# A change to a kernel

A Trainium2 kernel in raw Bass. Each change is traced through the code before it is run; then its result is given, and at the end why.

## The inputs

From the reference program:

~~~python
kernel_name = 'mk_conv_seq_d2_conv_nchw384_r2_5b8438'
~~~

The reference program's inputs, by name, type and shape:

~~~text
x: float32 [16, 192, 56, 56]
L0_conv_pw_w: float32 [192, 192]
L0_conv_pw_g: float32 [192]
L0_conv_pw_b: float32 [192]
L0_conv_pw_m: float32 [192]
L0_conv_pw_v: float32 [192]
L0_conv_dwk_w: float32 [192, 1, 13, 13]
L0_conv_dwk_g: float32 [192]
L0_conv_dwk_b: float32 [192]
L0_conv_dwk_m: float32 [192]
L0_conv_dwk_v: float32 [192]
L0_conv_dw1_w: float32 [192]
L0_conv_dw1_g: float32 [192]
L0_conv_dw1_b: float32 [192]
L0_conv_dw1_m: float32 [192]
L0_conv_dw1_v: float32 [192]
L1_conv_ln1_g: float32 [192]
L1_conv_ln1_b: float32 [192]
L1_conv_ln2_g: float32 [192]
L1_conv_ln2_b: float32 [192]
L1_conv_gamma1: float32 [192]
L1_conv_gamma2: float32 [192]
L1_conv_att_alpha: float32 [4]
L1_conv_att_w1: float32 [192, 1, 1, 1]
L1_conv_att_w3: float32 [192, 1, 3, 3]
L1_conv_att_w5: float32 [192, 1, 5, 5]
L1_conv_att_wk: float32 [192, 192]
L1_conv_att_wv: float32 [192, 192]
L1_conv_att_wr: float32 [192, 192]
L1_conv_att_wo: float32 [192, 192]
L1_conv_sp_decay: float32 [2, 192]
L1_conv_sp_first: float32 [2, 192]
L1_conv_ffn_alpha: float32 [4]
L1_conv_ffn_w1: float32 [192, 1, 1, 1]
L1_conv_ffn_w3: float32 [192, 1, 3, 3]
L1_conv_ffn_w5: float32 [192, 1, 5, 5]
L1_conv_ffn_wk: float32 [768, 192]
L1_conv_ffn_wv: float32 [192, 768]
L1_conv_ffn_wr: float32 [192, 192]
~~~

## The kernel

This version passes the check below. Parts that the changes do not touch are left out, as marked.

~~~python
from contextlib import ExitStack
import concourse.bass as bass
from concourse import mybir
F32 = mybir.dt.float32
F32R = mybir.dt.float32r
ALU = mybir.AluOpType
ACT = mybir.ActivationFunctionType
AX_X = mybir.AxisListType.X
C = 192
W = 56
HW = W * W
CT = 96
KT = C // CT
HID = 4 * C
HT = HID // 128
G = 8
NG = C // G
PJ = W // 2
K13, K5, K3 = 13, 5, 3
PITCH = 62
PXC = 2 * W
PXP = PITCH + W
JC = 4
NCH = PJ // JC
TC = JC * PXC
NQ = NCH
UNITS = 2 * NQ
ROWS_AT = [3, 5, 6, 8, 9, 11, 12]
RESIDUAL_AT = [5, 7, 8, 10, 11, 12, 13]
RING = 4
QT = HW // NQ
QW = W // NQ
LN_EPS = 1e-5
BN_EPS = 1e-5
NEG = -1e30
VEC = ["pw_v", "dwk_v", "dw1_v", "pw_g", "dwk_g", "dw1_g", "pw_b", "dwk_b", "dw1_b",
       "pw_m", "dwk_m", "dw1_m", "dw1_w", "ln1_g", "ln1_b", "ln2_g", "ln2_b", "gamma1", "gamma2",
       "dec0", "dec1", "first0", "first1"]
NV = len(VEC)
V = {n: i for i, n in enumerate(VEC)}
def band(k):
    dmax = (k // 2 + 1) // 2
    centre = 2 * PITCH * dmax + PXP - 1
    return dmax, centre, 2 * centre + 2, 2 * PITCH * 2 * dmax + PXP
def free(ap, pattern, offset=0):
    return bass.AP(ap.tensor, ap.offset + offset, [list(ap.ap[0])] + pattern)
def dram(t, offset, pattern):
    return bass.AP(t.tensor, offset, pattern)
def taps_view(ap, k, centre):
    return free(ap, [[PITCH, k], [1, k]], centre - (k // 2) * (PITCH + 1))
def rounded(ap):
    return ap.bitcast(F32R)
def split_matmul(pe, bank, w, x, start, stop):
    (w_hi, w_lo), (x_hi, x_lo) = ([rounded(p) for p in t] for t in (w, x))
    pe.matmul(bank, w_hi, x_hi, start=start, stop=False)
    pe.matmul(bank, w_hi, x_lo, start=False, stop=False)
    return pe.matmul(bank, w_lo, x_hi, start=False, stop=stop)
class Mem:
    def __init__(self, nc, ctx):
        self.nc, self.ctx = nc, ctx
    def sb(self, name, shape, dt=F32):
        return self.ctx.enter_context(self.nc.sbuf_tensor(name, shape, dt))
    def ps(self, name, shape=(128, 512)):
        return self.ctx.enter_context(self.nc.psum_tensor(name, list(shape), F32))
    def sem(self, name):
        return self.ctx.enter_context(self.nc.semaphore(name))
def pair_batch(t, B, b, offset=None):
    row = B * G * PJ
    return dram(t, b * G * PJ if offset is None else offset, [[row, PXC], [PXC * row, NG], [1, G * PJ]])
def pair_group(t, B, g):
    row = B * G * PJ
    return dram(t, g * PXC * row, [[row, PXC], [1, row]])
def band_blocks(ap, count):
    return free(ap, [[PITCH, count], [1, W]])
def blocks(ap):
    return ap.rearrange("p (n w) -> p n w", w=W)
def load_band_rows(eng, wt, f_d, at, length, cols, signal):
    for r, (lo, hi) in enumerate(((PITCH, cols), (0, cols - W))):
        eng.dma_start(wt[r * W:(r + 1) * W, :, lo:hi],
                      dram(f_d, at + (PITCH * r + lo), [[1, W], [length, G], [1, hi - lo]])).then_inc(signal, 16)
def by_group(t):
    return t[:, :, :].rearrange("p (g c) j -> p g (c j)", g=NG)
def prepare(nc, ins, keep, wpw, shift_pw, f13_d, f5a_d, f5f_d, sa_d, sf_d, bias_d):
    with ExitStack() as ctx:
        m = Mem(nc, ctx)
# ... lines 86 to 111 left out
        step = m.sem("prep_steps")
# ... lines 113 to 142 left out
        def _(dve):
            done = [0]
            def link(ins_):
                done[0] += 1
                ins_.then_inc(step, 1)
                dve.wait_ge(step, done[0])
            link(dve.memset(f13[:, :, :], 0.0))
            link(dve.memset(f5[:, :, :, :], 0.0))
# ... lines 151 to 154 left out
            dve.scalar_tensor_tensor(uw[:, :, :], rates[:, :, 2:4], 1.0 / HW,
                                     keep.decay[:, :, :], ALU.mult, ALU.add).then_inc(var_ready, 1)
            dve.wait_ge(root, 2)
            link(dve.reciprocal(sd[:, :, :], sd[:, :, :]))
# ... lines 159 to 207 left out
        def _(act):
# ... lines 209 to 211 left out
            act.wait_ge(var_ready, 3)
            act.activation(keep.bonus[:, :, :], uw[:, :, :], ACT.Exp).then_inc(expo, 1)
            act.wait_ge(step, folds[0])
            act.dma_start(f13_d.rearrange("(k p) n -> p k n", p=CT), f13[:, :, :]).then_inc(stored, 16)
# ... lines 216 to 221 left out
def pointwise(nc, B, x, wpw, shift_pw, xpw_d):
    with ExitStack() as ctx:
# ... lines 224 to 226 left out
        NB = 7
# ... lines 228 to 232 left out
        PAIRS = PJ // 2
        block = ctx.enter_context(nc.Block())
        def load(sp, b, u):
            sp.dma_start(xin[u][:, :, :], dram(x, b * C * HW, [[HW, CT], [CT * HW, KT], [1, HW]])
                         ).then_inc(loaded[u], 16)
        @block.sync
        def _(sp):
            load(sp, 0, 0)
            load(sp, 1, 1)
            with sp.Fori(0, B // 2 - 1) as i:
                for u in range(2):
                    sp.wait_ge(ps_ready, (i * 2 + u + 1) * PAIRS)
                    load(sp, i * 2 + (u + 2), u)
        @block.tensor
        def _(pe):
            with pe.Fori(0, B // 2) as i:
                for u in range(2):
                    pe.wait_ge(loaded[u], i * 16 + 16)
                    for jp in range(PAIRS):
                        pe.wait_ge(ps_free, i * (2 * PAIRS) + (u * PAIRS + jp + 1))
                        bank = ps[jp % NB]
                        for q in range(2):
                            j = 2 * jp + q
                            for k in range(KT):
                                mm = pe.matmul(bank[0:PXC, q * C:(q + 1) * C],
                                               xin[u][:, k, j * PXC:(j + 1) * PXC], wpw[:, k, :],
                                               start=(k == 0), stop=(k == KT - 1))
                        mm.then_inc(ps_ready, 1)
        @block.vector
        def _(dve):
            dve.sem_inc(ps_free, NB)
            with dve.Fori(0, B // 2) as i:
                for u in range(2):
                    dve.wait_ge(stored[u], i * 16 + 16)
                    for jp in range(PAIRS):
                        dve.wait_ge(ps_ready, i * (2 * PAIRS) + (u * PAIRS + jp + 1))
                        dve.tensor_tensor(
                            xp[u][:, :, 2 * jp:2 * jp + 2],
                            ps[jp % NB][0:PXC, 0:2 * C].rearrange("p (q c) -> p c q", q=2),
                            free(shift_pw[0:PXC, :], [[1, C], [0, 2]]), ALU.add).then_inc(ps_free, 1)
        @block.scalar
        def _(act):
            for u in range(2):
                act.sem_inc(stored[u], 16)
            with act.Fori(0, B // 2) as i:
                for u in range(2):
                    act.wait_ge(ps_free, i * (2 * PAIRS) + ((u + 1) * PAIRS + NB))
                    act.dma_start(pair_batch(xpw_d, B, i * 2 + u),
                                  by_group(xp[u])
                                  ).then_inc(stored[u], 16)
            for u in range(2):
                act.wait_ge(stored[u], 16 * (B // 2 + 1))
def depthwise(nc, B, name, src, k, f_d, dst, bias_d, stats):
    dmax, centre, length, cols = band(k)
    BLOCKS = 2 * (2 * dmax + 1)
    N = B * PJ
    assert N <= 512
    with ExitStack() as ctx:
# ... lines 291 to 295 left out
        SLOTS = 4
# ... lines 297 to 317 left out
        BASE = 2 * G
        def channel(i, n):
            group = n // G
            return group % 2, n % G, i * (2 * G) + (n + 1), i + (group // 2 + 1)
        @block.sync
        def _(sp):
            def place(g):
                return [g * (PXC * B * G * PJ), g * G, g * (G * length)]
            def load_input(at, u):
                sp.dma_start(raw[u][:, :, :, :].rearrange("p b c j -> p (b c j)"),
                             dram(src, at[0], [[B * G * PJ, PXC], [1, B * G * PJ]])).then_inc(in_loaded[u], 16)
            def load_bias(at, u):
                sp.dma_start(col[u][:, :], dram(bias_d, at[1], [[0, PXC], [1, G]])).then_inc(in_loaded[u], 16)
            def load_bands(at, u):
                load_band_rows(sp, wt[u], f_d, at[2], length, cols, w_loaded[u])
# ... lines 333 to 348 left out
        def _(pe):
            pe.sem_inc(conv_done, BASE)
            with pe.Fori(0, NG // 2) as i:
                for n in range(2 * G):
# ... lines 353 to 357 left out
                    for d in order:
                        lo, hi = max(0, -d), min(PJ, PJ - d)
                        at = PXC * (dmax - d)
                        mm = split_matmul(pe, ps[cc][0:PXC, lo * B:hi * B],
                                          [x[:, at:at + PXC] for x in wp[n % SLOTS]],
                                          [flat(x)[:, (lo + d) * B:(hi + d) * B] for x in zp[n % SLOTS]],
                                          d == 0, d == order[-1])
                    mm.then_inc(conv_done, 1)
        @block.gpsimd
        def _(pool):
# ... lines 368 to 382 left out
        def _(dve):
            s1, s2 = [by_image(s[:, :]) for s in stats]
            dve.memset(s1, 0.0).then_inc(cleared, 1)
            dve.memset(s2, 0.0).then_inc(cleared, 1)
            dve.wait_ge(cleared, 2)
            dve.sem_inc(summed, G + 1)
            dve.sem_inc(squared, G + 1)
            dve.sem_inc(squares_summed, 1)
            with dve.Fori(0, NG // 2) as i:
                for n in range(2 * G):
# ... lines 393 to 399 left out
                    dve.wait_ge(squared, number + (G + 1))
                    dve.tensor_add(s2, s2, sq[:, :, :]).then_inc(squares_summed, 1)
        @block.scalar
        def _(act):
# ... lines 404 to 406 left out
            def round_parts(i, n):
                u, cc, number, loads = channel(i, n)
                act.wait_ge(conv_done, i * (2 * G) + (n + 1 + BASE - SLOTS))
                if cc == 0:
                    act.wait_ge(w_loaded[u], loads * 32)
                    act.wait_ge(in_loaded[u], loads * 32)
                act.activation(rounded(blocks(wp[n % SLOTS][0][:, :])), band_blocks(wt[u][:, cc, :], BLOCKS), ACT.Copy
                               ).then_inc(rounded_done, 1)
                act.activation(rounded(zp[n % SLOTS][0][:, :, :]), by_pair(raw[u][:, :, cc, :]), ACT.Copy
                               ).then_inc(rounded_done, 1)
            def groups(i, last):
                for n in range(2 * G):
                    u, cc, _, _ = channel(i, n)
                    if n + AHEAD < 2 * G or not last:
                        round_parts(i, n + AHEAD)
                    if cc == 0:
                        act.wait_ge(stored[u], i * 16 + 16)
                        act.wait_ge(squared, i * (2 * G) + (G * u + 1))
                        act.wait_ge(summed, i * (2 * G) + (G * u + 1))
                    act.wait_ge(conv_done, i * (2 * G) + (BASE + n + 1))
                    act.activation(out[u][:, :, cc, :], ps[cc][0:PXC, 0:N].rearrange("p (j b) -> p b j", b=B), ACT.Gelu,
                                   bias=col[u][:, cc:cc + 1]).then_inc(ps_free, 1)
                    if cc == G - 1:
                        act.wait_ge(ps_free, i * (2 * G) + (G * (u + 2)))
                        act.dma_start(pair_group(dst, B, i * 2 + u),
                                      out[u][:, :, :, :].rearrange("p b c j -> p (b c j)")).then_inc(stored[u], 16)
            AHEAD = 3
# ... lines 434 to 440 left out
def omni(nc, B, name, src, f_d, s_d, ones, dst, rs, ms):
    dmax, _, length, cols = band(K5)
    BLOCKS = 2 * (2 * dmax + 1)
    N = B * PJ
    ROWS = PXC + 1
    assert N <= 512
    with ExitStack() as ctx:
# ... lines 448 to 452 left out
        SLOTS = 4
        wp = [[m.sb(f"{name}_band{s}_part{n}", [ROWS, BLOCKS * W]) for n in range(2)] for s in range(SLOTS)]
        zp = [[m.sb(f"{name}_in{s}_part{n}", [ROWS, B, 1 + PJ + 1]) for n in range(2)] for s in range(SLOTS)]
        NB = 4
# ... lines 457 to 475 left out
        H = G // 2
        BASE = 2 * G
        W_LOADS, IN_LOADS = 48, 16
# ... lines 479 to 481 left out
        def channel(i, n):
            group = n // G
            return group % 2, n % G, i * (2 * G) + (n + 1), i + (group // 2 + 1)
        @block.sync
        def _(sp):
            def place(g):
                return [g * (PXC * B * G * PJ), g * (G * length), g * (G * cols)]
            def load_input(at, u):
                sp.dma_start(raw[u][:, :, :, :].rearrange("p b c j -> p (b c j)"),
                             dram(src, at[0], [[B * G * PJ, PXC], [1, B * G * PJ]])).then_inc(in_loaded[u], 16)
            def load_bands(at, u):
                load_band_rows(sp, wt[u], f_d, at[1], length, cols, w_loaded[u])
                sp.dma_start(wt[u][PXC:ROWS, :, :], dram(s_d, at[2], [[G * cols, 1], [cols, G], [1, cols]])
                             ).then_inc(w_loaded[u], 16)
# ... lines 496 to 511 left out
        def _(pe):
            pe.sem_inc(conv_done, BASE)
            with pe.Fori(0, NG // 2) as i:
                for n in range(2 * G):
# ... lines 516 to 520 left out
                    for d in order:
                        at = PXC * (dmax + d)
                        mm = split_matmul(pe, by_image(ps[n % NB][0:PXC, 0:N]),
                                          [x[:, at:at + PXC] for x in wp[n % SLOTS]],
                                          [x[:, :, 1 + d:1 + d + PJ] for x in zp[n % SLOTS]],
                                          d == 0, d == order[-1])
                    mm.then_inc(conv_done, 1)
        @block.gpsimd
        def _(pool):
# ... lines 530 to 548 left out
            def scale(i, g, half):
                u, _, number, loads = channel(i, g * G)
                part = slice(half * H, (half + 1) * H)
                if half == 0:
                    dve.wait_ge(in_loaded[u], loads * IN_LOADS)
                    dve.wait_ge(conv_done, number + (G - 1))
                dve.tensor_mul(z[u][0:PXC, :, part, :], raw[u][:, :, part, :], of_table(rs_ps)).then_inc(scaled, 1)
            def centre_(i, g, half):
                v = z[g % 2][0:PXC, :, half * H:(half + 1) * H, :]
                dve.wait_ge(scaled, i * 4 + (2 * g + half + 1))
                dve.tensor_sub(v, v, of_table(ms_ps)).then_inc(centred, 1)
            def rest_of_band(i, n):
                u, cc, number, _ = channel(i, n)
                p = wp[n % SLOTS]
                dve.wait_ge(band_high, number)
                dve.tensor_tensor(rounded(blocks(p[1][:, :])), band_blocks(wt[u][:, cc, :], BLOCKS), blocks(p[0][:, :]),
                                  ALU.subtract).then_inc(band_split, 1)
            def groups(i, last):
                for n in range(2 * G):
                    cc = n % G
                    rest_of_band(i, n)
                    if cc >= H and (n // G == 0 or not last):
                        (scale, centre_)[(cc - H) // 2](i, n // G + 1, cc % 2)
# ... lines 572 to 578 left out
        def _(act):
# ... lines 580 to 584 left out
            def round_parts(i, n):
                u, cc, number, loads = channel(i, n)
                act.wait_ge(conv_done, i * (2 * G) + (n + 1 + BASE - SLOTS))
                if cc == 0:
                    act.wait_ge(w_loaded[u], loads * W_LOADS)
                act.activation(rounded(blocks(wp[n % SLOTS][0][:, :])), band_blocks(wt[u][:, cc, :], BLOCKS), ACT.Copy
                               ).then_inc(band_high, 1)
                act.wait_ge(centred, i * 4 + (2 * (n // G) + cc // H + 1))
                act.activation(rounded(inner(zp[n % SLOTS][0])), z[u][:, :, cc, :], ACT.Copy
                               ).then_inc(in_high, 1)
            def groups(i, last):
                for n in range(2 * G):
                    u, cc, _, _ = channel(i, n)
                    if n + AHEAD < 2 * G or not last:
                        round_parts(i, n + AHEAD)
                    if cc == 0:
                        act.wait_ge(stored[u], i * 16 + 16)
                    act.wait_ge(conv_done, i * (2 * G) + (BASE + n + 1))
                    act.activation(out[u][:, :, cc, :], by_image(ps[n % NB][0:PXC, 0:N]), ACT.Copy
                                   ).then_inc(ps_free, 1)
                    if cc == G - 1:
                        act.wait_ge(ps_free, i * (2 * G) + (G * (u + 1) + NB))
                        act.dma_start(pair_group(dst, B, i * 2 + u),
                                      out[u][:, :, :, :].rearrange("p b c j -> p (b c j)")).then_inc(stored[u], 16)
            AHEAD = 3
# ... lines 610 to 614 left out
            for u in range(2):
                act.wait_ge(stored[u], 16 * (NG // 2 + 1))
def norm_scales(nc, name, s1, s2, s1_d=None, s2_d=None, kept_d=None):
    with ExitStack() as ctx:
        m = Mem(nc, ctx)
# ... lines 620 to 625 left out
        step = m.sem(f"{name}_steps")
        block = ctx.enter_context(nc.Block())
        @block.sync
        def _(sp):
            if s1_d is not None:
                sp.dma_start(s1[:, :], s1_d).then_inc(loaded, 16)
                sp.dma_start(s2[:, :], s2_d).then_inc(loaded, 16)
            if kept_d is not None:
                sp.dma_start(kept_d, s1[:, :]).then_inc(kept, 16)
                sp.wait_ge(kept, 16)
        @block.vector
        def _(dve):
# ... lines 638 to 645 left out
            dve.wait_ge(step, 3)
            dve.tensor_scalar(s2[:, :], s2[:, :], 0.0, LN_EPS, ALU.max, ALU.add).then_inc(var_ready, 1)
            dve.wait_ge(root, 1)
            dve.reciprocal(s2[:, :], s2[:, :]).then_inc(step, 1)
            dve.wait_ge(step, 4)
            if kept_d is not None:
                dve.wait_ge(kept, 16)
            dve.tensor_mul(s1[:, :], mean[:, :], s2[:, :]).then_inc(step, 1)
        @block.scalar
        def _(act):
            act.wait_ge(var_ready, 1)
            act.activation(s2[:, :], s2[:, :], ACT.Sqrt).then_inc(root, 1)
def turned(bank, rows):
    return free(bank[0:rows, :], [[PXC, JC], [-1, PXC]], PXC - 1)
def by_pixel(ap):
    return ap.rearrange("p (j r w) -> p j r w", j=JC, r=2)
def attention(nc, B, keep, mix_d, y_d, sy_d, tok_d, s1_d, s2_d):
    LOW, END = 128, C - 128
    TILES = 3 * (B // 2)
    XR = NCH + 2
    CY = C + 1
    with ExitStack() as ctx:
# ... lines 668 to 670 left out
        Y = m.sb("residual_pairs", [PXC, CY, PJ])
# ... lines 672 to 676 left out
        s2 = m.sb("tok_square_sum", [PXC, PJ])
        junk = m.sb("tok_squares", [PXC, C])
        zu_ps = [m.ps(f"proj_ps{i}") for i in range(2)]
        o_ps = [m.ps(f"out_ps{i}") for i in range(2)]
        x_loaded = m.sem("mix_low_loaded")
        ends_loaded = m.sem("mix_ends_loaded")
        y_loaded = m.sem("residual_loaded")
# ... lines 684 to 688 left out
        out_ps_ready = m.sem("attention_out_in_psum")
        tok_done = m.sem("tok_done")
        sq_done = m.sem("tok_squared")
        stored = m.sem("tok_stored")
        O = [m.sb(f"run_max{u}", [128, 1 + QT]) for u in range(RING)]
        AX = [m.sb(f"decay_exponent{u}", [128, QT]) for u in range(2)]
        A = [m.ps(f"decay_factor{u}") for u in range(2)]
        E = [m.sb(f"input_factor{u}", [128, QT]) for u in range(RING)]
        EV = [m.sb(f"input_times_v{u}", [128, QT]) for u in range(2)]
        PQ = m.ps("sums_state", (128, 2, 512))
        Q, P = PQ[:, 0, 0:QT], PQ[:, 1, 0:QT]
# ... lines 700 to 717 left out
        block = ctx.enter_context(nc.Block())
        def need(eng, sem, value):
            if value > 0:
                eng.wait_ge(sem, value)
        columns_at = [p for p in range(UNITS) if p not in ROWS_AT]
        class Unit:
            def __init__(self, n, step, rows, q, position):
                self.n, self.step, self.rows, self.q, self.position = n, step, rows, q, position
                self.tile = step if rows else step - 1
                self.slot, self.way = n % RING, 0 if rows else 1
                part = 1 if self.tile % 3 == 1 else 0
                self.bonus = keep.bonus[:, part, self.way:self.way + 1]
                self.decay = keep.decay[:, part, self.way:self.way + 1]
                self.decay_ps = decay_ps[:, 2 * part + self.way:2 * part + self.way + 1]
            def count(self, before=0):
                return self.n + 1 - before
        steps, line = [], []
        for step in range(TILES + 1):
# ... lines 736 to 745 left out
        def near(unit, distance):
            n = unit.n + distance
            return line[n] if 0 <= n < len(line) else None
        def turns(step):
            return (2, 1, 0)[step % 3]
        entry = {}
        for step in range(TILES):
# ... lines 753 to 759 left out
        def bank(e):
            return zu_ps[e % 2]
        def low_slot(image, t):
            return (NCH * image + t) % XR
        def finished(step):
            pair, kind = divmod(step - 3, 3)
            return 2 * pair + kind if step >= 3 and kind < 2 else None
        def group_at(step, position):
            if step == TILES:
                return position - 1 if position > 0 else None
            return RESIDUAL_AT.index(position) if position in RESIDUAL_AT else None
        def part_of(t, unit):
            if unit.rows:
                return t[:, unit.tile % 2, unit.q * QT:(unit.q + 1) * QT].rearrange("p (a b) -> p a b", b=W)
            by_column = t[:, unit.tile % 2, :].rearrange("p (r w) -> p w r", r=W)
            return by_column[:, unit.q * QW:(unit.q + 1) * QW, :]
        def grid(t):
            return t[:, 0:QT].rearrange("p (a b) -> p a b", b=W)
        @block.sync
        def _(sp):
            row = B * G * PJ
            LG, EG = LOW // G, END // G
            def groups(t, b, first, count):
                return dram(t, b * G * PJ + first * PXC * row, [[row, PXC], [PXC * row, count], [1, G * PJ]])
            def in_groups(t, count):
                return t.rearrange("p (g c) j -> p g (c j)", g=count)
            def load_low(image):
                sp.dma_start(in_groups(X0[:, :, :], LG), groups(mix_d, image, 0, LG)).then_inc(x_loaded, 16)
            def load_ends(pair):
                for n in range(2):
                    sp.dma_start(in_groups(X2[:, n * END:(n + 1) * END, :], EG), groups(mix_d, 2 * pair + n, LG, EG)
                                 ).then_inc(ends_loaded, 16)
            def load_y(image):
                sp.dma_start(in_groups(Y[:, 0:C, :], NG), groups(y_d, image, 0, NG)).then_inc(y_loaded, 16)
                sp.dma_start(Y[:, C, :], dram(sy_d, image * PJ, [[B * PJ, PXC], [1, PJ]])).then_inc(y_loaded, 16)
            def store(image):
                sp.wait_ge(sq_done, PJ * (image + 1))
                sp.dma_start(groups(tok_d, image, 0, NG), in_groups(Y[:, 0:C, :], NG)).then_inc(stored, 16)
                for d, t in ((s1_d, Y[:, C, :]), (s2_d, s2[:, :])):
                    sp.dma_start(dram(d, image * PJ, [[B * PJ, PXC], [1, PJ]]), t).then_inc(stored, 16)
                sp.wait_ge(stored, 48 * (image + 1))
                if image + 1 < B:
                    load_y(image + 1)
            load_low(0)
            load_ends(0)
            load_y(0)
            for step in range(TILES + 2):
                pair, kind = divmod(step, 3)
                if step < TILES and kind < 2 and 2 * pair + kind + 1 < B:
                    sp.wait_ge(bank_ready, entry["turn", step, NCH - 1, turns(step) - 1] + 1)
                    load_low(2 * pair + kind + 1)
                    if kind == 0 and 2 * pair + 2 < B:
                        load_ends(pair + 1)
                if finished(step) is not None:
                    store(finished(step))
        @block.tensor
        def _(pe):
            def turn(step, t):
                for half in range(turns(step)):
                    e = entry["turn", step, t, half]
                    need(pe, bank_read, e - 1)
                    for jj in range(JC):
                        tr = pe.transpose(bank(e)[:, jj * PXC:(jj + 1) * PXC], (X0, X2)[half][:, :, JC * t + jj],
                                          keep.ident[0:PXC, 0:PXC])
                    tr.then_inc(bank_ready, 1)
            def project(step, t):
                pair, kind = divmod(step, 3)
                low = [x_low[:, low_slot(2 * pair + n, t), :] for n in range(2)]
                for o in range(3):
                    e = entry["project", step, t, o]
                    need(pe, bank_read, e - 1)
                    to = bank(e)
                    if kind == 1:
                        for n in range(2):
                            pe.matmul(to[n * END:(n + 1) * END, 0:TC], keep.w_low[:, o, LOW:C], low[n],
                                      start=True, stop=False)
                    else:
                        pe.matmul(to[:, 0:TC], keep.w_low[:, o, 0:LOW], low[kind // 2], start=True, stop=False)
                    part = (0, 2, 1)[kind]
                    pe.matmul(to[:, 0:TC], keep.w_end[:, o, part * 128:(part + 1) * 128], x_end[:, t, :],
                              start=False, stop=True).then_inc(bank_ready, 1)
            def project_out(image, group):
                pair, n = divmod(image, 2)
                att = [rS[:, tile % 4, :] for tile in (3 * pair + 2 * n, 3 * pair + 1)]
                if group == 0:
                    pe.wait_ge(g_done, 3 * pair + 2 + n)
                for jp in (2 * group, 2 * group + 1):
                    need(pe, tok_done, image * (PJ // 2) + jp - 1)
                    for q in range(2):
                        j = 2 * jp + q
                        to = o_ps[jp % 2][0:PXC, q * CY:(q + 1) * CY]
                        pe.matmul(to, att[0][:, PXC * j:PXC * (j + 1)], keep.wo[:, 0, :], start=True, stop=False)
                        mm = pe.matmul(to, att[1][:, PXC * j:PXC * (j + 1)], keep.wo[:, 1 + n, :],
                                       start=False, stop=True)
                    mm.then_inc(out_ps_ready, 1)
            for step in range(TILES + 2):
                done = finished(step)
                if step < TILES:
                    pair, kind = divmod(step, 3)
                    if kind < 2:
                        pe.wait_ge(x_loaded, 16 * (2 * pair + kind + 1))
                    if kind == 0:
                        pe.wait_ge(ends_loaded, 32 * (pair + 1))
                    for t in range(2):
                        turn(step, t)
                    for t in range(NCH):
                        project(step, t)
                        if t + 2 < NCH:
                            turn(step, t + 2)
                        if t > 1 and done is not None:
                            project_out(done, t - 2)
                    if done is not None:
                        project_out(done, NCH - 2)
                        project_out(done, NCH - 1)
                elif done is not None:
                    for group in range(NCH):
                        project_out(done, group)
        @block.scalar
        def _(act):
            def mix(step, t, half):
                if t >= NCH or half >= turns(step):
                    return
                e = entry["turn", step, t, half]
                pair, kind = divmod(step, 3)
                to = (x_low[:, low_slot(2 * pair + kind, t), :], x_end[:, t, :])[half]
                act.wait_ge(bank_ready, e + 1)
                act.activation(to, turned(bank(e), 128), ACT.Copy).then_inc(bank_read, 1)
            def evacuate(step, t, o):
                if t == 0 and o == 0:
                    need(act, g_done, step - 1)
                e = entry["project", step, t, o]
                act.wait_ge(bank_ready, e + 1)
                to = (kS[:, step % 2, :], vS[:, step % 2, :], rS[:, step % 4, :])[o]
                act.activation(to[:, TC * t:TC * (t + 1)], bank(e)[:, 0:TC], ACT.Copy).then_inc(bank_read, 1)
            def receptance(step):
                act.wait_ge(bank_read, entry["project", step, NCH - 1, 2] + 1)
                act.activation(rS[:, step % 4, :], rS[:, step % 4, :], ACT.Sigmoid).then_inc(sr_done, 1)
                act.preload_act_table_set("natural_log_exp_and_others")
            def input_factor(unit):
                act.wait_ge(e_arg, unit.count())
                act.activation(E[unit.slot][:, :], E[unit.slot][:, :], ACT.Exp).then_inc(e_exp, 1)
            def decay_factor(unit):
                act.wait_ge(a_arg, unit.count())
                need(act, p_done, unit.count(2))
                act.activation(A[unit.slot % 2][:, 0:QT], AX[unit.slot % 2][:, :], ACT.Exp, bias=unit.decay
                               ).then_inc(a_exp, 1)
            def log(unit):
                e = E[unit.slot][:, :]
                act.wait_ge(d_done, unit.count())
                act.activation(e, e, ACT.Ln).then_inc(ln_done, 1)
            def invert(unit):
                e = E[unit.slot][:, :]
                act.wait_ge(ln_done, unit.count())
                act.activation(e, e, ACT.Exp, scale=-1.0).then_inc(rec_done, 1)
            def column_k(unit):
                if unit is None or unit.rows:
                    return
                if unit.q == 0:
                    act.wait_ge(bank_read, entry["project", unit.tile, NCH - 1, 0] + 1)
                need(act, wkv_done, unit.count(RING))
                act.activation(grid(E[unit.slot]), part_of(kS, unit), ACT.Copy).then_inc(kt_done, 1)
            def squares(image, group):
                for j in range(JC * group, JC * (group + 1)):
                    act.wait_ge(tok_done, image * (PJ // 2) + j // 2 + 1)
                    need(act, sq_done, image * PJ + j)
                    act.activation(junk[:, :], Y[:, 0:C, j], ACT.Square, accum_out=s2[:, j:j + 1]
                                   ).then_inc(sq_done, 1)
            for step in range(TILES + 1):
                done = finished(step)
                rows = step < TILES
                if rows:
                    for half in range(2):
                        mix(step, 0, half)
                if step == 0:
                    for half in range(2):
                        mix(step, 1, half)
                    for t in range(2):
                        for o in range(3):
                            evacuate(step, t, o)
                        for half in range(2):
                            mix(step, t + 2, half)
                    input_factor(line[0])
                    decay_factor(line[0])
                for unit in steps[step]:
                    after, second = near(unit, 1), near(unit, 2)
                    t = second.q if second is not None and second.rows and second.step == step else None
                    column_k(second)
                    if t is not None:
                        evacuate(step, t, 0)
                    if after is not None:
                        input_factor(after)
                    if t is not None:
                        evacuate(step, t, 1)
                    if after is not None:
                        decay_factor(after)
                    if t is not None:
                        evacuate(step, t, 2)
                    log(unit)
                    if t is not None:
                        mix(step, t + 2, 0)
                    invert(unit)
                    if t is not None:
                        mix(step, t + 2, 1)
                    if rows and step and unit.position == 0:
                        for half in range(2):
                            mix(step, 1, half)
                    if rows and unit.position == UNITS - 3:
                        receptance(step)
                    if done is not None:
                        group = group_at(step, unit.position - 1)
                        if group is not None:
                            squares(done, group)
                if done is not None:
                    if step == TILES:
                        squares(done, NCH - 2)
                    squares(done, NCH - 1)
            for group in range(NCH):
                squares(B - 1, group)
        @block.gpsimd
        def _(pool):
            def exponents(unit):
                need(pool, wkv_done, unit.count(RING))
                pool.wait_ge(o_done, unit.count())
                o, e = O[unit.slot], E[unit.slot]
                k = kS[:, unit.tile % 2, unit.q * QT:(unit.q + 1) * QT] if unit.rows else e[:, :]
                pool.tensor_tensor(e[:, :], k, o[:, 1:1 + QT], ALU.subtract).then_inc(e_arg, 1)
                pool.wait_ge(carry_done, unit.count())
                need(pool, a_exp, unit.count(2))
                pool.tensor_tensor(AX[unit.slot % 2][:, :], o[:, 0:QT], o[:, 1:1 + QT], ALU.subtract
                                   ).then_inc(a_arg, 1)
            def weigh(unit):
                if unit.rows:
                    pool.wait_ge(bank_read, entry["project", unit.tile, unit.q, 1] + 1)
                    need(pool, wkv_done, unit.count(2))
                else:
                    pool.wait_ge(wkv_done, max(unit.count(2), unit_of[unit.tile, True, NQ - 1].count()))
                pool.wait_ge(e_exp, unit.count())
                pool.tensor_tensor(grid(EV[unit.slot % 2]), grid(E[unit.slot]), part_of(vS, unit), ALU.mult
                                   ).then_inc(ev_done, 1)
            def divide(unit):
                pool.wait_ge(n_done, unit.count())
                pool.wait_ge(rec_done, unit.count())
                pool.tensor_tensor(part_of(vS, unit), grid(EV[unit.slot % 2]), grid(E[unit.slot]), ALU.mult
                                   ).then_inc(wkv_done, 1)
            exponents(line[0])
            for unit in line:
                before, after = near(unit, -1), near(unit, 1)
                at_once = unit.step == 1 and unit.position == 0
                if at_once:
                    divide(before)
# ... lines 1010 to 1016 left out
        def _(dve):
            dve.tensor_copy(decay_ps, keep.decay[:, :, :].rearrange("p k n -> p (k n)")).then_inc(decay_kept, 1)
            dve.wait_ge(decay_kept, 1)
            def run_max(unit):
                if unit.rows:
                    dve.wait_ge(bank_read, entry["project", unit.tile, unit.q, 0] + 1)
                    k = kS[:, unit.tile % 2, unit.q * QT:(unit.q + 1) * QT]
                else:
                    dve.wait_ge(kt_done, unit.tile * NQ + unit.q + 1)
                    k = E[unit.slot][:, :]
                o = O[unit.slot]
                if unit.q == 0:
                    dve.memset(o[:, 0:1], NEG).then_inc(carry_done, 1)
                    start = NEG
                else:
                    former = unit_of[unit.tile, unit.rows, unit.q - 1]
                    dve.wait_ge(o_done, former.count())
                    start = O[former.slot][:, QT:QT + 1]
                    dve.tensor_copy(o[:, 0:1], start).then_inc(carry_done, 1)
                dve.tensor_tensor_scan(o[:, 1:1 + QT], free(unit.decay_ps, [[0, QT]]), k, start,
                                       ALU.add, ALU.max).then_inc(o_done, 1)
            def scan(unit, n, state, added):
                start = last[unit_of[unit.tile, unit.rows, unit.q - 1].slot][:, n:n + 1] if unit.q else 0.0
                return dve.tensor_tensor_scan(state, A[unit.slot % 2][:, 0:QT], added[:, :], start,
                                              ALU.mult, ALU.add)
            def sums(unit):
                dve.wait_ge(e_exp, unit.count())
                dve.wait_ge(a_exp, unit.count())
                need(dve, kept, unit.count(1))
                need(dve, d_done, unit.count(1))
                scan(unit, 0, Q, E[unit.slot]).then_inc(q_done, 1)
                dve.wait_ge(ev_done, unit.count())
                need(dve, n_done, unit.count(1))
                scan(unit, 1, P, EV[unit.slot % 2]).then_inc(p_done, 1)
            def outputs(unit):
                e, ev = E[unit.slot][:, :], EV[unit.slot % 2][:, :]
                dve.wait_ge(q_done, unit.count())
                dve.scalar_tensor_tensor(e, e, unit.bonus, Q, ALU.mult, ALU.add
                                         ).then_inc(d_done, 1)
                dve.wait_ge(p_done, unit.count())
                dve.scalar_tensor_tensor(ev, ev, unit.bonus, P, ALU.mult, ALU.add
                                         ).then_inc(n_done, 1)
                dve.tensor_copy(last[unit.slot][:, :], PQ[:, :, QT - 1]).then_inc(kept, 1)
            def gate(tile):
                r = rS[:, tile % 4, :]
                dve.wait_ge(sr_done, tile + 1)
                dve.wait_ge(wkv_done, unit_of[tile, False, NQ - 1].count())
                dve.tensor_tensor(r, vS[:, tile % 2, :], r, ALU.mult).then_inc(g_done, 1)
            def add_residual(image, group):
                if group == 0:
                    dve.wait_ge(y_loaded, 32 * (image + 1))
                for jp in (2 * group, 2 * group + 1):
                    dve.wait_ge(out_ps_ready, image * (PJ // 2) + jp + 1)
                    y = Y[:, :, 2 * jp:2 * jp + 2]
                    dve.tensor_tensor(y, o_ps[jp % 2][0:PXC, 0:2 * CY].rearrange("p (q c) -> p c q", q=2), y, ALU.add
                                      ).then_inc(tok_done, 1)
            for n in range(2):
                run_max(line[n])
            for step in range(TILES + 1):
                done = finished(step)
                for unit in steps[step]:
                    if unit.position == 1 and step > 1:
                        gate(step - 2)
                    sums(unit)
                    outputs(unit)
                    if near(unit, 2) is not None:
                        run_max(near(unit, 2))
                    if done is not None:
                        group = group_at(step, unit.position)
                        if group is not None:
                            add_residual(done, group)
            add_residual(B - 2, NCH - 1)
            gate(TILES - 1)
            for group in range(NCH):
                add_residual(B - 1, group)
def feed_forward(nc, B, ins, keep, mix_d, tok_d, out):
    C0, C1 = 128, C - 128
    with ExitStack() as ctx:
        m = Mem(nc, ctx)
        X = [m.sb(f"ffn_mix{u}", [PXC, C, PJ]) for u in range(2)]
        T = [m.sb(f"ffn_tok{u}", [PXC, C, PJ]) for u in range(2)]
# ... lines 1098 to 1103 left out
        WIDE = C + C
# ... lines 1105 to 1110 left out
        KW = 3
# ... lines 1112 to 1148 left out
        CH = 2 * NCH
        W_LOADS = 128
        def hidden_bank(n, h):
            return h_ps[((HT + 1) * n + 1 + h) % 2]
        def r_bank(n):
            return h_ps[(HT + 1) * n % 2]
        @block.tensor
        def _(pe):
            pe.wait_ge(w_split, 8)
            def turn(i, n, src, banks, free_sem, ready):
                u, t = n // NCH % 2, n % NCH
                pe.wait_ge(free_sem, i * (CH * 2) + (2 * n + 2))
                for c in range(2):
                    rows, part = ((C0, slice(0, C0)), (C1, slice(C0, C)))[c]
                    for jj in range(JC):
                        tr = pe.transpose(banks[c][0:rows, jj * PXC:(jj + 1) * PXC],
                                          src[u][:, part, JC * t + jj], keep.ident[0:PXC, 0:PXC])
                    tr.then_inc(ready, 1)
            def product(bank, w, x, start, stop=False):
                return pe.matmul(bank, rounded(w), rounded(x), start=start, stop=stop)
            def of_input(n, bank, w0_hi, w0_lo, w1_hi, w1_lo):
                hi, lo = x0[n % 2]
                end = x1[n % 2]
                product(bank, w0_hi, hi[:, :], True)
                product(bank, w0_hi, lo[:, :], False)
                product(bank, w0_lo, hi[:, :], False)
                product(bank, w1_hi, end[:, :], False)
                return product(bank, w1_lo, end[:, :], False, True)
            def images(i, last):
                for n in range(CH):
# ... lines 1179 to 1186 left out
                    product(bank[0:C1], wr_parts[0][:, HI1], lo[:, :], False)
                    product(bank, wr_parts[1][:, HI_LO], x1[n % 2][:, :], False, True).then_inc(r_end_ready, 1)
                    for h in range(HT):
                        if h == 1:
# ... lines 1191 to 1208 left out
                    for h in range(HT):
                        pe.wait_ge(kl_ready, i * (CH * HT) + (HT * n + h + 1 + KW))
                        product(bank[0:C1], wv_parts[:, h, HI1], k_lo[:, h, :], False)
                    product(bank, wv_parts[:, HT - 1, HI_LO], k_hi[:, HT - 1, :], False, True).then_inc(v_ready, 1)
                    pe.wait_ge(gv_done, i * (CH * 2) + (2 * n + 4))
                    first = v_ps[0][0:C0, 0:TC]
                    for h in range(HT):
                        product(first, wv_parts[:, h, HI], k_hi[:, h, :], h == 0)
                        product(first, wv_parts[:, h, HI], k_lo[:, h, :], False)
                        mm = product(first, wv_parts[:, h, LO], k_hi[:, h, :], False, h == HT - 1)
                    mm.then_inc(v_ready, 1)
            pe.wait_ge(x_loaded[0], 16)
            turn(0, 0, X, z_ps, xl_ready, zt_ready)
# ... lines 1222 to 1225 left out
        def _(act):
# ... lines 1227 to 1235 left out
            def high_of_mix(i, n):
                act.wait_ge(zt_ready, i * (CH * 2) + (2 * n + 1))
                act.activation(rounded(x0[n % 2][0][:, :]), turned(z_ps[0], C0), ACT.Copy).then_inc(xh_ready, 1)
                act.wait_ge(zt_ready, i * (CH * 2) + (2 * n + 2))
                act.activation(rounded(x1[n % 2][0:C1, :]), turned(z_ps[1], C1), ACT.Copy).then_inc(xh_ready, 1)
            def images(i, last):
                for n in range(CH):
# ... lines 1243 to 1250 left out
                    for h in range(HT):
                        act.wait_ge(relu_done, i * (CH * HT) + (HT * n + h + 1 + HT))
                        act.activation(whole[h % KW][:, :], whole[h % KW][:, :], ACT.Square).then_inc(kk_ready, 1)
                        act.wait_ge(kk_ready, i * (CH * HT) + (HT * n + h + 1))
                        act.activation(rounded(kk[n % 2][0][:, h, :]), whole[h % KW][:, :], ACT.Copy
# ... lines 1256 to 1282 left out
            def images(i, last):
                for n in range(CH):
                    for h in range(HT):
                        pool.wait_ge(kh_ready, i * (CH * HT) + (HT * n + h + 1))
                        pool.tensor_tensor(rounded(kk[n % 2][1][:, h, :]), whole[h % KW][:, :],
                                           kk[n % 2][0][:, h, :], ALU.subtract).then_inc(kl_ready, 1)
# ... lines 1289 to 1292 left out
        def _(dve):
# ... lines 1294 to 1298 left out
            for to, of in ((end[:, C:C + C1], end[:, C0:C]), (end[:, LO], end[:, HI]),
                           (wk_lo[1][C1:128, :], wk_hi[1][C1:128, :])):
                dve.tensor_tensor(rounded(to), of, of, ALU.subtract).then_inc(w_split, 1)
            dve.sem_inc(relu_done, HT)
            dve.sem_inc(gv_done, 4)
# ... lines 1304 to 1308 left out
            def rest_of_mix(i, n):
                hi, lo = x0[n % 2]
                end = x1[n % 2]
                dve.wait_ge(xh_ready, i * (CH * 2) + (2 * n + 1))
                dve.tensor_tensor(rounded(lo[:, :]), turned(z_ps[0], C0), hi[:, :], ALU.subtract).then_inc(xl_ready, 1)
                dve.wait_ge(xh_ready, i * (CH * 2) + (2 * n + 2))
                dve.tensor_tensor(rounded(end[C1:2 * C1, :]), turned(z_ps[1], C1), end[0:C1, :], ALU.subtract
                                  ).then_inc(xl_ready, 1)
            def images(i, last):
                for n in range(CH):
# ... lines 1319 to 1331 left out
                    for done, c, bank in ((0, 1, end), (1, 0, v_ps[0][0:C0, 0:TC])):
                        dve.wait_ge(v_ready, i * (CH * 2) + (2 * n + done + 1 + 4))
                        dve.wait_ge(g_ready, i * (CH * 2) + (2 * n + 2 + 2))
                        dve.wait_ge(res_done, i * (CH * 2) + (2 * n + done + 1))
                        dve.tensor_mul(gv[c][:, :], bank, sg[n % 2][c][:, :]).then_inc(gv_done, 1)
                        dve.wait_ge(stored[n % 2], i * (32 * NCH) + 32 * (n // 2 + 1))
                        dve.wait_ge(gv_done, i * (CH * 2) + (2 * n + done + 1 + 4))
                        dve.wait_ge(tt_ready, i * (CH * 2) + (2 * n + 2))
                        dve.tensor_tensor(res[n % 2][c][:, :], gv[c][:, :], t_ps[c][0:(C0, C1)[c], 0:TC], ALU.add
# ... lines 1341 to 1353 left out
            def load(b, u):
                sp.dma_start(by_group(X[u]), pair_batch(mix_d, B, b)).then_inc(x_loaded[u], 16)
                sp.dma_start(by_group(T[u]), pair_batch(tok_d, B, b)).then_inc(t_loaded[u], 16)
            def images(i, reload):
                for n in range(CH):
                    u, t = n // NCH, n % NCH
                    at = [i * (2 * C * HW) + (u * C * HW + t * TC + c * C0 * HW) for c in range(2)]
                    if reload:
                        at = [sp.snap(a) for a in at]
                    sp.wait_ge(res_done, i * (CH * 2) + (2 * n + 2 + 2))
                    for c in range(2):
                        sp.dma_start(dram(out, at[c], [[HW, (C0, C1)[c]], [1, TC]]), res[n % 2][c][:, :]
                                     ).then_inc(stored[n % 2], 16)
                    if t == NCH - 1 and reload:
                        load(i * 2 + (u + 2), u)
# ... lines 1369 to 1376 left out
    def __init__(self, outer, m):
        self.ident = outer.sb("identity", [PXP, PXP])
        self.w_low = m.sb("kvr_weights_low", [128, 3, C])
        self.w_end = m.sb("kvr_weights_ends", [128, 3, 3 * 128])
        self.wo = m.sb("attention_out_weights", [128, 3, C + 1])
        self.decay = m.sb("wkv_decay", [128, 2, 2])
        self.bonus = m.sb("wkv_bonus", [128, 2, 2])
def build(nc, B, ins, out, debug=None):
    scratch = lambda name, shape: (debug or {}).get(name) or nc.dram_tensor(name, shape, F32).ap()
# ... lines 1386 to 1438 left out
    both = np.zeros((3, 2, C - 128, 3, 128), np.float32)
# ... lines 1440 to 1443 left out
    wo = t(l1("att_wo"))
# ... lines 1445 to 1463 left out
def kernel(**inputs):
    import concourse.bacc as bacc
    from concourse.bass_utils import run_bass_kernel_spmd
    arrays = layout(inputs)
    B = arrays["x"].shape[0]
    nc = bacc.Bacc("TRN2", target_bir_lowering=False, num_devices=1)
    ins = {n: nc.dram_tensor(n, a.shape, mybir.dt.from_np(a.dtype), kind="ExternalInput").ap()
           for n, a in arrays.items()}
    out = nc.dram_tensor("out", [B, C, W, W], F32, kind="ExternalOutput").ap()
    build(nc, B, ins, out)
    return run_bass_kernel_spmd(nc, [arrays], core_ids=[0]).results[0]["out"]
~~~

## The check

Each version is built for the chip and then run in the instruction-level simulator with its race detector on. The run must end, and the outputs must be finite and agree with the reference within bounds. A version can fail by a data race, a semaphore race, a deadlock, NaN or inf, wrong values, a read of memory that it has not written, or a refusal by the build. The simulator fills memory that was never written with NaN and refuses most reads of bytes that still belong to an earlier tile.

## Change 1, to the kernel above

~~~diff
--- before.py
+++ after.py
@@ -794,6 +794,7 @@
                 sp.dma_start(Y[:, C, :], dram(sy_d, image * PJ, [[B * PJ, PXC], [1, PJ]])).then_inc(y_loaded, 16)
             def store(image):
                 sp.wait_ge(sq_done, PJ * (image + 1))
+                sp.wait_ge(tok_done, (PJ // 2) * (image + 1))
                 sp.dma_start(groups(tok_d, image, 0, NG), in_groups(Y[:, 0:C, :], NG)).then_inc(stored, 16)
                 for d, t in ((s1_d, Y[:, C, :]), (s2_d, s2[:, :])):
                     sp.dma_start(dram(d, image * PJ, [[B * PJ, PXC], [1, PJ]]), t).then_inc(stored, 16)
@@ -843,14 +844,18 @@
                 att = [rS[:, tile % 4, :] for tile in (3 * pair + 2 * n, 3 * pair + 1)]
                 if group == 0:
                     pe.wait_ge(g_done, 3 * pair + 2 + n)
+                if group == 0:
+                    pe.wait_ge(y_loaded, 32 * (image + 1))
                 for jp in (2 * group, 2 * group + 1):
                     need(pe, tok_done, image * (PJ // 2) + jp - 1)
+                    need(pe, sq_done, image * PJ + 2 * (jp - 1))
                     for q in range(2):
                         j = 2 * jp + q
                         to = o_ps[jp % 2][0:PXC, q * CY:(q + 1) * CY]
                         pe.matmul(to, att[0][:, PXC * j:PXC * (j + 1)], keep.wo[:, 0, :], start=True, stop=False)
-                        mm = pe.matmul(to, att[1][:, PXC * j:PXC * (j + 1)], keep.wo[:, 1 + n, :],
-                                       start=False, stop=True)
+                        pe.matmul(to, att[1][:, PXC * j:PXC * (j + 1)], keep.wo[:, 1 + n, :],
+                                  start=False, stop=False)
+                        mm = pe.matmul(to, keep.ident[0:PXC, 0:PXC], Y[:, :, j], start=False, stop=True)
                     mm.then_inc(out_ps_ready, 1)
             for step in range(TILES + 2):
                 done = finished(step)
@@ -920,10 +925,11 @@
                 act.activation(grid(E[unit.slot]), part_of(kS, unit), ACT.Copy).then_inc(kt_done, 1)
             def squares(image, group):
                 for j in range(JC * group, JC * (group + 1)):
-                    act.wait_ge(tok_done, image * (PJ // 2) + j // 2 + 1)
+                    jp, q = divmod(j, 2)
+                    act.wait_ge(tok_done, image * (PJ // 2) + jp + 1)
                     need(act, sq_done, image * PJ + j)
-                    act.activation(junk[:, :], Y[:, 0:C, j], ACT.Square, accum_out=s2[:, j:j + 1]
-                                   ).then_inc(sq_done, 1)
+                    act.activation(junk[:, :], o_ps[jp % 2][0:PXC, q * CY:q * CY + C], ACT.Square,
+                                   accum_out=s2[:, j:j + 1]).then_inc(sq_done, 1)
             for step in range(TILES + 1):
                 done = finished(step)
                 rows = step < TILES
@@ -954,6 +960,10 @@
                         decay_factor(after)
                     if t is not None:
                         evacuate(step, t, 2)
+                    if done is not None:
+                        group = group_at(step, unit.position - 1)
+                        if group is not None:
+                            squares(done, group)
                     log(unit)
                     if t is not None:
                         mix(step, t + 2, 0)
@@ -965,10 +975,6 @@
                             mix(step, 1, half)
                     if rows and unit.position == UNITS - 3:
                         receptance(step)
-                    if done is not None:
-                        group = group_at(step, unit.position - 1)
-                        if group is not None:
-                            squares(done, group)
                 if done is not None:
                     if step == TILES:
                         squares(done, NCH - 2)
@@ -1063,13 +1069,11 @@
                 dve.wait_ge(wkv_done, unit_of[tile, False, NQ - 1].count())
                 dve.tensor_tensor(r, vS[:, tile % 2, :], r, ALU.mult).then_inc(g_done, 1)
             def add_residual(image, group):
-                if group == 0:
-                    dve.wait_ge(y_loaded, 32 * (image + 1))
                 for jp in (2 * group, 2 * group + 1):
                     dve.wait_ge(out_ps_ready, image * (PJ // 2) + jp + 1)
                     y = Y[:, :, 2 * jp:2 * jp + 2]
-                    dve.tensor_tensor(y, o_ps[jp % 2][0:PXC, 0:2 * CY].rearrange("p (q c) -> p c q", q=2), y, ALU.add
-                                      ).then_inc(tok_done, 1)
+                    dve.tensor_copy(y, o_ps[jp % 2][0:PXC, 0:2 * CY].rearrange("p (q c) -> p c q", q=2)
+                                    ).then_inc(tok_done, 1)
             for n in range(2):
                 run_max(line[n])
             for step in range(TILES + 1):
~~~

### Trace

1. Diff in order.
   - `store`: SP gains a wait on `tok_done`.
   - `project_out`: PE gains waits on `y_loaded` and `sq_done`. Each group becomes three matmuls, the last with `keep.ident[0:PXC, 0:PXC]` and `Y[:, :, j]`, into `o_ps[jp % 2]`.
   - `squares`: ACT reads `o_ps[jp % 2]`, columns q*193 to q*193+191, instead of `Y`.
   - ACT loop: `squares` moves from after `receptance` to before `log`.
   - `add_residual`: DVE loses the `y_loaded` wait, and the add becomes a `tensor_copy` from PSUM into `Y`.

2. Shapes and operands. PXC = 112, C = 192, CY = 193, PJ = 28, PXP = 118. `Y` is [112, 193, 28], so `Y[:, :, j]` is 112 partitions by 193 elements at step 28. The stationary `ident[0:112, 0:112]` gives 112 rows of output, matching `to` [112, 193]. The pair takes 2*193*4 = 1544 bytes, below the 2048 of one bank. Both operands are fp32 in SBUF and the output is PSUM, so PE can run it. `ident` already serves `pe.transpose` over the same square. DVE has one PSUM input and ACT may read PSUM. All of these are legal.

3. Accumulation flags. For q = 0 the order is start=True, middle, stop=True; then q = 1 starts. Does the second start spoil q = 0? The Trainium skill's PSUM page says it clears the written-bits of the bank and not the data, and q = 0 has no further matmul to come. Each third matmul finds its own bits set and adds. The result is att0 + att1 + Y.

4. Who fills `Y` before PE reads it? `load_y` writes columns 0..191 and column 192 on all 112 partitions for all 28 pairs, each DMA adding 16. PE waits at group 0 for 32 (image 0) or 32*(image+1); groups 1..6 follow on the same queue. The full row count is loaded, so the zeros of the identity meet only finite values. Column 192 carries the residual sum as before.

5. Is DVE's write of `Y` ordered after PE's read? The increment of `out_ps_ready` sits on the q = 1 identity matmul. Matmuls complete in program order by the Trainium skill's TensorE page, so both columns 2jp and 2jp+1 have been read. DVE waits for image*14+jp+1. PE may meanwhile read columns of jp+1, which are different bytes.

6. The removed DVE wait on `y_loaded`. It also protected `Y` and `s2` from the preceding store. For image 1 the chain is now: SP waits `stored` 48, `load_y(1)`, PE waits `y_loaded` 64, `out_ps_ready`, DVE copy, `tok_done`, ACT writes `s2`. Each link is a semaphore wait. `load_y(1)` itself comes after `sq_done` 28 and `tok_done` 14, hence after all PE reads, DVE writes and ACT reads of image 0.

7. PSUM reuse. Bank jp%2 was last used by pair jp-2. PE waits for `tok_done` of image*14+jp-1 and `sq_done` of image*28+2(jp-1).
   - Image 0, jp = 0 and 1: values at or below 0, skipped; the banks are fresh here.
   - jp = 2: `tok_done` 1, `sq_done` 2, covering squares j = 0, 1 of pair 0.
   - jp = 13: `sq_done` 24, covering pair 11.
   - Image 1, jp = 0: 26, covering j = 24, 25, pair 12 in bank 0. jp = 1: 28, covering pair 13.
   
   ACT against DVE in one bank: ACT waits `tok_done` for jp, so DVE's read has finished. DVE's next read there needs PE's write of jp+2, which needs both squares. No two engines meet in a bank.

8. Can the new PE wait on ACT close a cycle? PE runs `project(t)`, `turn(t+2)`, `project_out(t-2)`. So out(g) precedes project(g+3), and out(g) now needs squares(g-1). On ACT, evacuate(t) sits at position ROWS_AT[t]-2 = 1, 3, 4, 6, 7, 9, 10. Squares(g) sits at RESIDUAL_AT[g]+1 = 6, 8, 9, 11, 12, 13, then after the loop.
   - out(1) before project(4): squares(0) at 6, evacuate(4) at 7.
   - out(2) before project(5): squares(1) at 8, evacuate(5) at 9.
   - out(3) before project(6): squares(2) at 9, evacuate(6) at 10.
   - out(4), out(5), out(6) follow every project; the next step's `mix` comes after squares(6).
   
   The margin is one position each, but positive.

9. The other direction: does squares(g) wait for PE work held back by later ACT work? out(g) follows project(g+2) and turn(g+4), which need at most evacuate(g+2) read, at 4, 6, 7, 9, 10 for g = 0..4. Squares come at 6, 8, 9, 11, 12. At position 6, `mix(5)` now follows squares(0), yet out(0) precedes turn(5) on PE. At position 9, squares(2) needs out(2), which precedes project(5). Both close.

10. Squares before `log`: does DVE's add_residual(g) need that log? It runs at position p-1, after `sums`, `outputs` and `run_max` of position p+1. ACT at p has already done `input_factor` of p+1, which needs `e_arg`, hence that `run_max` finished. DVE then has only the copy left before it. The DVE side of step 8: run_max for the row unit at 11 runs at 9 and needs project(5), thus the copies of group 1, which DVE made at 7; for project(6), at 10, the copies of group 2 were at 8. For project(4), at 7, group 0 was copied at 5.

11. Step TILES has column units only. DVE copies group position-1, ACT squares group position-2, then 5 and 6 after the loop; PE has only outs there. squares(4) at 6 needs the copy at 5, whose sums need factors and `ev_done` of unit 5. Pool's interleaving is partly left out, but the ACT work that exponents and weigh of that unit wait for sits at earlier positions. Image B-1 follows in plain group order, and its out(0) waits for squares of B-2.

12. SP and PE. PE at step 4 blocks at out(0) of image 1 until `y_loaded` 64. SP issues that in step 3's `store(0)`, which needs only step 3's turns and squares(6) at the end of ACT's step 3. SP's wait for the last turn of step 4 comes later. No cycle appears.

13. Semaphores. `sq_done` is incremented only by ACT, each time behind its own wait; `tok_done` only by DVE; `y_loaded` cannot run ahead, since image+1 is loaded after the store. `junk` and `s2` keep the same self-wait. Numerically the sum changes only in fp32 order, and squares see the same values that DVE stores.

14. Weighing. No fault was found. The riskiest new access is PE's rewrite of `o_ps` behind ACT's squares with its feedback into the schedule; `need(pe, sq_done, image * PJ + 2 * (jp - 1))` orders it, and the RESIDUAL_AT against ROWS_AT positions keep it free of a cycle. The forecast is a pass, with residual doubt on a deadlock through the omitted Pool order.

Verdict before the run: it passes the check (chance of passing: 88 in 100).

### Result

The version passed the check. It also gave the right result on a Trainium2 chip.

## Why change 1 passed

A near version failed with a data race:

~~~text
PsumBankConflict: PSUM bank conflict (core 0): Activation READ(out_ps0) and the earlier DVE READ(out_ps0) both use PSUM bank 2, partitions 0-31, and nothing orders them: the earlier instruction is DVE instruction #1458 and engine Activation is only synchronized with DVE instructions through #1453.
Prior Instruction I-18296 : DVE TensorCopy wait:S[attention_out_in_psum]>=1 out=[dt.float32@residual_pairs_set:[[5404, 112], [28, 193], [1, 2]]] in=[dt.float32@out_ps0_set:[[512, 112], [1, 193], [193, 2]]]  update:S[tok_done]++1
[cut]
~~~

From that version to this one:

~~~diff
--- before.py
+++ after.py
@@ -927,5 +927,5 @@
                 for j in range(JC * group, JC * (group + 1)):
                     jp, q = divmod(j, 2)
-                    act.wait_ge(out_ps_ready, image * (PJ // 2) + jp + 1)
+                    act.wait_ge(tok_done, image * (PJ // 2) + jp + 1)
                     need(act, sq_done, image * PJ + j)
                     act.activation(junk[:, :], o_ps[jp % 2][0:PXC, q * CY:q * CY + C], ACT.Square,
@@ -961,4 +961,8 @@
                     if t is not None:
                         evacuate(step, t, 2)
+                    if done is not None:
+                        group = group_at(step, unit.position - 1)
+                        if group is not None:
+                            squares(done, group)
                     log(unit)
                     if t is not None:
@@ -972,9 +976,7 @@
                     if rows and unit.position == UNITS - 3:
                         receptance(step)
-                    if done is not None:
-                        group = group_at(step, unit.position)
-                        if group is not None:
-                            squares(done, group)
-                if step == TILES:
+                if done is not None:
+                    if step == TILES:
+                        squares(done, NCH - 2)
                     squares(done, NCH - 1)
             for group in range(NCH):
~~~

The easiest break is bank sharing. `squares` now reads `o_ps[jp % 2]`, the bank that DVE's `tensor_copy` also reads. `act.wait_ge(tok_done, image * (PJ // 2) + jp + 1)` starts ACT only after that copy has completed.

The near version waited on `out_ps_ready` instead, the same signal that releases DVE. Both readers were then free together. The repair also moved `squares` one position later and before `log`; that place alone does not put ACT behind the copy, so the new wait is what orders the two reads. The message names the pair: ACT's read of `out_ps0` against DVE #1458, the `TensorCopy` waiting for `attention_out_in_psum` >= 1, with ACT synchronized only through #1453. The deciding rule is in the message and in the Trainium skill's PSUM page: two engines may not use one bank and quadrant together, reads against reads included.

On the other side, `need(pe, sq_done, image * PJ + 2 * (jp - 1))` stops PE from rewriting the bank before ACT has read both halves of pair jp-2. A version without it was not run. That wait makes PE depend on ACT, and the printed positions keep it acyclic: squares of groups 0, 1 and 2 run at positions 6, 8 and 9, before evacuations 4, 5 and 6 at 7, 9 and 10.

`Y` stays safe without DVE's `y_loaded` wait, because PE waits for it and passes the order on through `out_ps_ready`.

The trace in hindsight. The forecast was right. Step 7 decided it: it ordered ACT behind DVE by `tok_done` and PE's rewrite behind both readers. Steps 8 to 10 then ruled out, for the steps before TILES, the cycle that the new PE wait could have made. Step 11 rested partly on Pool's left-out order, and its positions at step TILES depend on the left-out construction of `steps`. The simulator pass settles its deadlock doubt for the simulator, and the correct chip run shows that this version also finished there.

To carry over. When a second engine starts to read a PSUM bank, check that it waits for the first reader's completion rather than for the shared producer, and that the next writer waits for both. Then check that the writer's new wait closes no cycle through later work on the new reader's queue.
